# A change to a kernel

A Trainium2 kernel in raw Bass. Each change is traced through the code before it is run; then its result is given, and at the end why.

## The inputs

The reference program's inputs, by name, type and shape:

~~~text
x: float32 [8, 256, 512]
ctx_1024: float32 [8, 256, 256]
fside_BxSx2_0: float32 [8, 256, 2]
g_xattn: float32 [2]
g_ffn: float32 [2]
L0_xattn_Wq: float32 [512, 512]
L0_xattn_Wkv: float32 [256, 1024]
L0_xattn_Wout: float32 [512, 512]
L0_xattn_bout: float32 [512]
L0_ffn_w_gate: float32 [16, 512]
L0_ffn_wg: float32 [16, 512, 352]
L0_ffn_wu: float32 [16, 512, 352]
L0_ffn_wd: float32 [16, 352, 512]
L0_ffn_sg: float32 [512, 704]
L0_ffn_su: float32 [512, 704]
L0_ffn_sd: float32 [704, 512]
L1_xattn_Wq: float32 [512, 512]
L1_xattn_bq: float32 [512]
L1_xattn_Wk: float32 [256, 512]
L1_xattn_bk: float32 [512]
L1_xattn_Wv: float32 [256, 512]
L1_xattn_bv: float32 [512]
L1_xattn_Wkv_dca: float32 [256, 1024]
L1_xattn_bkv_dca: float32 [1024]
L1_xattn_qn_w: float32 [32]
L1_xattn_qn_b: float32 [32]
L1_xattn_kn_w: float32 [32]
L1_xattn_kn_b: float32 [32]
L1_xattn_kn_dca_w: float32 [32]
L1_xattn_kn_dca_b: float32 [32]
L1_xattn_Wo: float32 [512, 512]
L1_xattn_bo: float32 [512]
L1_ffn_gate_w: float32 [8, 512]
L1_ffn_W: float32 [512, 512]
L1_ffn_atoms: float32 [64, 4096]
L1_ffn_expert_atom_weights: float32 [8, 64]
L1_ffn_importance: float32 [8, 4096]
L1_ffn_mask_idx: int32 [4096]
~~~

## The kernel

This version passes the check below. Parts that the changes do not touch are left out, as marked.

~~~python
from contextlib import ExitStack
import numpy as np
import concourse.bass as bass
from concourse import mybir
F32 = mybir.dt.float32
F32R = mybir.dt.float32r
BF16 = mybir.dt.bfloat16
I32 = mybir.dt.int32
U32 = mybir.dt.uint32
ALU = mybir.AluOpType
ACT = mybir.ActivationFunctionType
AX = mybir.AxisListType
P = 128
D = 512
KD = D // P
CD = 256
KC = CD // P
B = 8
S = 256
T = B * S
NT = T // P
BT = S // P
# ... lines 23 to 32 left out
    def __init__(self, filled, freed, items, before=0):
        assert items % len(filled) == 0 and before % len(filled) == 0
        self.before = before // len(filled)
# ... lines 36 to 43 left out
def semaphores(nc, ctx, prefix):
    taken = []
    def clear():
        nc.clear_and_free_semaphores(taken)
        nc.all_engine_barrier()
    ctx.callback(clear)
    def sem(name):
        taken.append(nc.alloc_semaphore(prefix + name))
        return taken[-1]
    return sem
def r32(ap):
    return ap.bitcast(F32)
# ... lines 56 to 67 left out
        eng.scalar_tensor_tensor(out=y, in0=a, scalar=1.5, in1=y, op0=ALU.add, op1=ALU.mult).then_inc(sem, c.inc())
def layer_norm_scales(eng, sem, c, x, st, w, out, tiles=slice(0, NT)):
# ... lines 70 to 73 left out
def layer_norm_scalars(eng, sem, c, st, w, out, tiles=slice(0, NT)):
# ... lines 75 to 80 left out
    eng.scalar_tensor_tensor(out=w[1], in0=w[1], scalar=0.25, in1=w[1],
                             op0=ALU.mult, op1=ALU.mult).then_inc(sem, c.inc())
    eng.wait_ge(sem, c.now)
    eng.scalar_tensor_tensor(out=w[0], in0=w[0], scalar=1.0 / D, in1=w[1],
                             op0=ALU.mult, op1=ALU.add).then_inc(sem, c.inc())
# ... lines 86 to 90 left out
    eng.scalar_tensor_tensor(out=out[:, :, 1], in0=w[2], scalar=-0.5, in1=w[3],
                             op0=ALU.mult, op1=ALU.mult).then_inc(sem, c.inc())
# ... lines 93 to 99 left out
        self.shared = sg.shape[1] // self.I
# ... lines 101 to 124 left out
def setup(nc, core, g_xattn, g_ffn):
    with ExitStack() as ctx:
        graw = ctx.enter_context(nc.sbuf_tensor("graw", [P, 4], F32))
        sem = semaphores(nc, ctx, "su_")
# ... lines 129 to 145 left out
def split_weights(nc, name, parts, raw, sync, vector, gpsimd, scalar=None):
    with ExitStack() as ctx:
        sem = semaphores(nc, ctx, name)
        loaded, hi_done, free = [sem(f"_loaded{i}") for i in range(2)], sem("_hi"), sem("_free")
# ... lines 150 to 155 left out
        def _(eng):
            for i in range(len(parts)):
# ... lines 158 to 160 left out
                if i >= 2:
                    eng.wait_ge(free, i - 1)
# ... lines 163 to 172 left out
        def _(eng):
            gpsimd[0](eng)
            for i in range(len(parts)):
                _, hi, lo, r = views(i)
                eng.wait_ge(hi_done, i + 1)
                eng.tensor_tensor(lo, r, r32(hi), ALU.subtract).then_inc(free, 1)
            eng.wait_ge(free, len(parts))
# ... lines 180 to 183 left out
def rope_tables(nc, ctx, pos, CS):
# ... lines 185 to 190 left out
    sb = lambda name, shape, dt=F32: ctx.enter_context(nc.sbuf_tensor(name, shape, dt))
# ... lines 192 to 195 left out
    sem = semaphores(nc, ctx, "rt_")
# ... lines 197 to 217 left out
        eng.scalar_tensor_tensor(out=A, in0=U, scalar=-HI, in1=A, op0=ALU.mult, op1=ALU.add).then_inc(vdone, c.inc())
        eng.wait_ge(vdone, c.now)
        eng.scalar_tensor_tensor(out=A, in0=U, scalar=-LO, in1=A, op0=ALU.mult, op1=ALU.add).then_inc(vdone, c.inc())
# ... lines 221 to 238 left out
def rope_attention(nc, core, ctx_d, pos, Wq, Wkv, Wout, bout, gate, add_column, columns_added, split):
    H, HD = 32, 16
    R = 2 * HD
    PAIRS = H // 2
    HALF = PAIRS // 2
    QUADS = H // 4
    LEAD = 2
    OH = 8
    NO = H // OH
# ... lines 248 to 250 left out
    VW = 3 * HD
    SCALE = 1.0 / HD ** 0.5
    END = B * PAIRS
    ITEMS_AT = {-15: ("X0",), -14: (("Q0", 0, 2),), -13: (("Q0", 2, 4),), -12: ("X1", "K0"), -11: (("Q1", 0, 1),),
                -10: (("Q1", 1, 3),), -9: (("Q1", 3, 4), ("K1", 0, 1)), -8: (("K1", 1, 2), "q0a"), -7: ("k0a",),
# ... lines 256 to 262 stand in the diff
    ROTATED = ("q0", "k0", "q1", "k1")
    ROTATE_AT = {-13: 0, -12: 1, -9: 2, -8: 3}
    HIGH_AT = {-12: 0, -11: 1, -8: 2, -7: 3}
    LOW_AT = {-11: 0, -10: 1, -7: 2, -6: 3}
    COLUMN_AT = {3: 0, 7: 1, 11: 2, 15: 3}
    SPLIT_AT, NRAW, NHIGH = -6, 4, 3
    def pieces(s):
# ... lines 270 to 276 stand in the diff
        return [f[1:] for f in sorted(found, key=lambda f: f[0])]
    def items(s):
        return [(b, n) for b, n, i, j in pieces(s) if j == TERMS.get(n[0], 1)]
    def due(s, table):
        return [(b, table[s - PAIRS * b]) for b in range(B) if s - PAIRS * b in table]
    number = {}
    for s_ in range(FIRST, LAST):
# ... lines 284 to 286 left out
    with ExitStack() as ctx:
        sb = lambda name, shape, dt=F32: ctx.enter_context(nc.sbuf_tensor("a_" + name, shape, dt))
        sem = semaphores(nc, ctx, "a_")
        wq, wkv, wo = sb("wq", [P, KD, D]), sb("wkv", [P, KC, 2 * D]), sb("wo", [P, KD, D])
# ... lines 291 to 293 left out
        one, ones = sb("one", [2, P]), sb("ones", [2, P], F32R)
# ... lines 295 to 299 left out
        V = [sb(f"V{i}", [P, BT, PAIRS * VW]) for i in range(2)]
        nm = sb("nm", [P, 4, 2, BT])
        den, rec = sb("den", [P, H, BT]), sb("rec", [P, H, BT])
        Pr = sb("P", [P, NP_, BT, S])
        PT = sb("PT", [P, NPT, BT, S])
        recw, recT = sb("recw", [P, 2, BT, OH, HD]), sb("recT", [P, 2, S])
        aT = [sb(f"aT{i}", [P, NO, S]) for i in range(2)]
# ... lines 307 to 309 left out
        O = ctx.enter_context(nc.psum_tensor("a_O", [P, 512], F32))
# ... lines 311 to 321 left out
        weighted_done, rec_wide, rec_turned, att_ready = [
            sem(n) for n in ("weighted_done", "rec_wide", "rec_turned", "att_ready")]
# ... lines 324 to 330 left out
        def bank(it):
            return W[number[it] % NW_]
# ... lines 333 to 336 left out
        def is_freed(eng, it):
            eng.wait_ge(We[number[it] % NW_], number[it] // NW_ + 1)
# ... lines 339 to 351 left out
        def part(n, i):
# ... lines 353 to 361 left out
        def _(eng):
# ... lines 363 to 366 left out
            def exchange(b, i):
# ... lines 368 to 370 left out
                for r in range(0, P, HD):
                    src = r + HD if r % R == 0 else r - HD
                    eng.dma_start(r32(qS[r:r + HD, quads, :]), r32(qT[src:src + HD, quads, :])).then_inc(swapped[i], 16)
# ... lines 374 to 383 left out
            def keep_piece(i):
# ... lines 385 to 388 left out
                eng.dma_start(split.parts[s, 0, 0:n, c:c + k * m],
                              r32(phigh[0:n, i % NHIGH, 0:k * m])).then_inc(phigh_out[i % NHIGH], 16)
# ... lines 391 to 397 left out
            eng.dma_start(wo[:, :, :], kview(Wout)).then_inc(wo_in, 16)
            eng.wait_ge(bias_set, 3)
            eng.dma_start(r32(bias[1:2, :]), r32(blow[:, :])).then_inc(bias_in, 16)
# ... lines 401 to 414 left out
        def _(eng):
            eng.memset(one[:, :], 1.0).then_inc(consts, 1)
# ... lines 417 to 460 left out
        def _(eng):
# ... lines 462 to 464 left out
            eng.sem_inc(all_scales, 1)
# ... lines 466 to 470 left out
            eng.tensor_copy(ones[:, :], one[:, :]).then_inc(bias_set, 1)
# ... lines 472 to 474 left out
            eng.tensor_tensor(blow[:, :], brow[:, :], r32(bias[0:1, :]), ALU.subtract).then_inc(bias_set, 1)
# ... lines 476 to 488 left out
            def rotate(b, n):
# ... lines 490 to 504 left out
                eng.sem_inc(*freed(it))
            def low_part(b, n):
                eng.wait_ge(hi_done, 4 * b + n + 1)
                eng.tensor_tensor(part(n, 1), as_part(rot[:, n % 2, :]), part(n, 0), ALU.subtract).then_inc(lo_done, 1)
            def unit(b, n):
                filled(eng, (b, n))
                until_scored(eng, b, "ab".index(n[-1]))
                eng.tensor_copy(unit_target(n), bank((b, n))[:, :].rearrange("p (g n) -> p g n", g=QUADS // 2)
                                ).then_inc(*freed((b, n)))
            def normalise(n):
                b, o = n // NO, n % NO
                eng.wait_ge(rec_turned, n + 1)
                if b >= 2:
                    filled(eng, (b - 2, "O1"))
                eng.tensor_tensor(aT[b % 2][:, o, :], O[:, 0:S], recT[:, n % 2, :], ALU.mult).then_inc(att_ready, 1)
            def add_out(b, t):
                xx = X[:, BT * b + t, :]
                filled(eng, (b, f"O{t}"))
                eng.scalar_tensor_tensor(out=xx, in0=bank((b, f"O{t}"))[:, :], scalar=gate, in1=xx,
                                         op0=ALU.mult, op1=ALU.add).then_inc(*freed((b, f"O{t}")))
            def out_stats(b, t):
# ... lines 526 to 532 stand in the diff
                    top(s + 1, 0)
                    top(s + 1, 1)
                if 0 <= s - 1 < END:
                    turned_back(s - 1)
                if 0 <= s < END:
# ... lines 538 to 543 left out
                if s % SLOTS == 2 and SLOTS < s <= END + 2:
# ... lines 545 to 547 left out
                for b, n in items(s - 1):
                    if n[0] == "O":
                        out_stats(b, int(n[1]))
                for b, n in items(s):
                    if n[0] == "O":
                        add_out(b, int(n[1]))
            for b, n in items(LAST - 1):
                if n[0] == "O":
                    out_stats(b, int(n[1]))
        @block.scalar
        def _(eng):
            def exponentials(g, j):
                i = (2 * g + j) % NP_
                h = 2 * (g % PAIRS) + j
# ... lines 562 to 572 left out
            def turned_denominators(n):
                eng.wait_ge(weighted_done, n + 1)
                ge(eng, att_ready, n - 1)
                eng.activation(recT[:, n % 2, :], O[:, S:2 * S], ACT.Copy).then_inc(rec_turned, 1)
# ... lines 577 to 583 left out
            def high_part(b, n):
# ... lines 585 to 587 left out
                eng.activation(part(n, 0).bitcast(F32R), as_part(rot[:, n % 2, :]), ACT.Copy).then_inc(hi_done, 1)
# ... lines 589 to 619 left out
        def _(eng):
            def free(it):
                ge(eng, We[number[it] % NW_], number[it] // NW_)
            def turn(it, srcs):
                free(it)
                at = 0
# ... lines 626 to 629 left out
            def product(it, terms, i, j, with_bias=False):
                if i == 0:
                    free(it)
                last = j == len(terms)
                for k in range(i, j):
                    m = eng.matmul(bank(it)[:, :], terms[k][0], terms[k][1], start=(k == 0),
                                   stop=(k == len(terms) - 1 and not with_bias))
                if last and with_bias:
                    eng.wait_ge(bias_set, 3)
                    eng.wait_ge(bias_in, 16)
                    m = eng.matmul(bank(it)[:, :], ones[:, :], bias[:, :], start=False, stop=True)
                if last:
                    m.then_inc(Wf, 1)
            def item(b, n, i0, i1):
                it = (b, n)
                tok = lambda t: slice(t * P, (t + 1) * P)
                if n[0] == "X":
                    t = int(n[1])
                    eng.wait_ge(xn_ready, BT * b + t + 1)
                    turn(it, [xn[:, t, tok(k)] for k in range(KD)])
                if n[0] == "Q":
                    t = int(n[1])
                    is_freed(eng, (b, f"X{t}"))
                    eng.wait_ge(wq_ready, 1)
                    product(it, [(xT[:, k, tok(t)], wq[:, k, :]) for k in range(KD)], i0, i1)
                if n[0] in "KV":
# ... lines 656 to 658 left out
                    product(it, [(cT[:, k, tok(t)], wkv[:, k, i * D:(i + 1) * D]) for k in range(KC)], i0, i1)
                if n[0] in "qk":
                    i, q0 = ROTATED.index(n[0:2]), QUADS // 2 * "ab".index(n[-1])
                    eng.wait_ge(lo_done, 4 * b + i + 1)
                    hl = (hlq if n[0] == "q" else hlk)[:, i // 2]
                    turn(it, [hl[:, 4 * q:4 * q + 4, :, :].rearrange("p h s e -> p (h s e)")
# ... lines 665 to 671 stand in the diff
                b, p = g // PAIRS, g % PAIRS
                if p % HALF == 0:
                    i = "ab"[p // HALF]
                    for n in ("q0" + i, "q1" + i, "k0" + i, "k1" + i):
                        is_freed(eng, (b, n))
# ... lines 677 to 679 left out
                for t in range(BT):
                    for half, q in enumerate((qT, qS)):
# ... lines 682 to 696 left out
            def weighted(n):
                b, o = n // NO, n % NO
                if o == 0:
                    is_freed(eng, (b, "V0"))
                    is_freed(eng, (b, "V1"))
                ge(eng, att_ready, n)
# ... lines 703 to 708 left out
                for k in range(BT):
                    for odd in range(2):
                        for j in range(4):
                            h = OH * o + 2 * j + odd
                            at = (h // 2) * VW + odd * HD
# ... lines 714 to 726 left out
def chosen_part(eng, sem, c, p, n, tri, gt, eq):
    a = p.unsqueeze(2).to_broadcast([P, p.shape[1], n, n])
    b = p.unsqueeze(3).to_broadcast([P, p.shape[1], n, n])
# ... lines 730 to 732 left out
    eng.tensor_tensor(eq, eq, tri.unsqueeze(1).to_broadcast([P, p.shape[1], n, n]), ALU.mult).then_inc(sem, c.inc())
    eng.tensor_tensor(gt, a, b, ALU.is_gt).then_inc(sem, c.inc())
def expert_ffn(nc, core, w_gate, split, gate, Wq, Wk, Wv, Wkv_dca, Wo, table):
    E, K, I = w_gate.shape[1], 4, split.I
    J = 3
    TAIL = I - 2 * P
    SHARED = 2
    BLOCK = P
    DENSE = SHARED * NT
    NR = (T * K + E * (BLOCK - 1)) // BLOCK
    NU = DENSE + NR
    REGION = T
    PADS = E * REGION
# ... lines 746 to 754 left out
    CENTRE = DENSE + 48
    ENTRIES, EARLY = 26, 4
    ENTRIES_BEFORE, ENTRIES_NEXT = (32, 56, 72), 40
    KEPT = 7
    SECOND = NT + KEPT
# ... lines 760 to 770 stand in the diff
            eng.wait_ge(sem, n)
    def turns(v):
        return v + 1 if v < NT else NT if v < SECOND else v + 1 - KEPT
    def row(v):
        return (turns(v) - 1) % XR
    xn_rows = nc.dram_tensor("b_xn_rows", [T + BLOCK, D], F32, kind="Internal").ap()
    y_rows = nc.dram_tensor("b_y_rows", [T + BLOCK, D], F32, kind="Internal").ap()
    core.xn_rows, core.y_rows = xn_rows, y_rows
    slots = nc.dram_tensor("b_slots", [PADS + BLOCK, 2], F32, kind="Internal").ap()
    with ExitStack() as ctx:
        sb = lambda n, shape, dt=F32: ctx.enter_context(nc.sbuf_tensor("b_" + n, shape, dt))
        sem = semaphores(nc, ctx, "b_")
# ... lines 783 to 793 left out
        mraw, mhigh = sb("mraw", [P, MROWS, ME]), sb("mhigh", [P, ME, MROWS], F32R)
        zero = r32(mhigh[:, 0:D // MROWS, :]).rearrange("p e r -> p (e r)")
# ... lines 796 to 799 left out
        late_low = nc.alloc_sbuf_tensor_at("b_late_low", [P, ME, MROWS], F32, offset=nc.sbuf_base - 4 * GT * E * E)
        early_low = ysb[:, 0:ME * MROWS // D, :].rearrange("p a d -> p (a d)").rearrange("p (e r) -> p e r", e=ME)
# ... lines 802 to 872 left out
        def _(eng):
# ... lines 874 to 893 left out
            def routed_ready(s):
                loaded(eng, s)
                eng.sem_inc(routed_in, 1)
# ... lines 897 to 907 left out
            def entries(r):
                ge(eng, entry_in[r % ENT], 16 * (r // ENT))
                at = eng.value_load(plan_i[0:1, 2, r:r + 1], min_val=0, max_val=PADS)
                eng.dma_start(entry[:, r, :], slots[bass.ds(at, BLOCK), :]).then_inc(entry_in[r % ENT], 16)
# ... lines 912 to 978 left out
        def _(eng):
            for i in range(NW):
                for w in (wh, wl):
                    eng.memset(r32(w[:, i, GATE + UP + 2 * D:RAW]), 0.0).then_inc(cleared, 1)
# ... lines 983 to 1016 left out
            def add_rows(v):
                r = v - DENSE
                if r:
                    prior = eng.value_load(plan_i[0:1, 3, r:r + 1], min_val=16, max_val=16 * NR)
                    eng.wait_ge(y_sent[1 - r % 2], prior)
                    eng.sem_inc(others_added, 1)
# ... lines 1023 to 1044 left out
        def _(eng):
            def turn_tokens(v):
# ... lines 1047 to 1050 left out
                else:
                    eng.wait_ge(x_got[row(v)], 16 * ((v - DENSE) // XR + 1))
# ... lines 1053 to 1149 left out
        def _(eng):
            def copy_out(v):
                r = v - DENSE
                if r == 0:
                    eng.wait_ge(y_free, DENSE)
                    eng.wait_ge(low_out, 16 * MDENSE)
# ... lines 1156 to 1189 left out
            def keep_high(i):
                eng.wait_ge(mhigh_done, 2 * (i + 1))
                eng.dma_start(kept(0, i), r32(mhigh[:, :, :])).then_inc(high_out, 16)
# ... lines 1193 to 1225 left out
            eng.wait_ge(high_out, 16 * MAPS)
            eng.wait_ge(low_out, 16 * MAPS)
        @block.vector
        def _(eng):
# ... lines 1230 to 1242 left out
            def tokens_low(v):
# ... lines 1244 to 1247 left out
                eng.tensor_tensor(low.rearrange("p k n -> p (k n)"), XT[:, :],
                                  r32(high).rearrange("p k n -> p (k n)"), ALU.subtract).then_inc(x_lo, 1)
            def acts_low(v):
                eng.wait_ge(a_hi, v + 1)
                ge(eng, y_done, v - 1)
                eng.tensor_tensor(al[:, v % 2, :], AT[:, 0:J * P], r32(ah[:, v % 2, :]), ALU.subtract).then_inc(a_lo, 1)
            def map_low(i, h):
# ... lines 1255 to 1257 left out
                eng.tensor_tensor(mlow(i)[:, :, rows], mraw[:, rows, :].rearrange("p r e -> p e r"),
                                  r32(mhigh[:, :, rows]), ALU.subtract).then_inc(mlow_done, 1)
# ... lines 1260 to 1314 left out
            def places(g):
# ... lines 1316 to 1330 left out
                eng.sem_inc(counts_used, 1)
                eng.sem_inc(ent_ready, 1)
            def make_plan():
# ... lines 1334 to 1346 left out
                eng.tensor_scalar(end_i[:, :], end[0:1, :], float(DENSE), None, ALU.add).then_inc(vseq, c.inc())
# ... lines 1348 to 1444 left out
def normed_attention(nc, core, weights, ctx_d, bq, bk, bv, bkv_dca, qn_w, qn_b, kn_w, kn_b,
                     kn_dca_w, kn_dca_b, bo_d, gate):
    H, HD = 16, 32
# ... lines 1448 to 1451 left out
    PAIRS = H // 2
    HALF = PAIRS // 2
    LEAD = 2
    QH = 4
    NQ = H // QH
    NP_, NPT = 6, 6
    NW_ = 3
    SCALE = 1.0 / HD ** 0.5
    END = B * PAIRS
# ... lines 1461 to 1472 stand in the diff
    NORMED = ("q0", "q1", "k1", "k0")
    SQUARED_AT = {-15: 0, -14: 1, -13: 2, -12: 3}
    SUMMED_AT = {-14: 0, -13: 1, -12: 2, -11: 3}
# ... lines 1476 to 1478 left out
    def items(s):
        found = []
        for b in range(B):
            for at, named in ITEMS_AT.items():
                if b < B - 1 or at < PAIRS:
                    found += [(b, n) for n in named if at + PAIRS * b - EARLIER.get((b, n), 0) == s]
            if b == B - 1:
                found += [(b, n) for n in LAST_AT.get(s - PAIRS * b, ())]
        found += [(0, n) for n in DCA_AT.get(s, ())]
        return [i for i in found if i[1][0] in "qk"] + [i for i in found if i[1][0] not in "qk"]
    def due(s, table):
        return [(b, table[s - PAIRS * b]) for b in range(B) if s - PAIRS * b in table]
    number = {}
    for s_ in range(FIRST, LAST):
        for it_ in items(s_):
            number[it_] = len(number)
# ... lines 1495 to 1500 stand in the diff
        mean = sb("mean", [4, 2 * H])
        bias = sb("bias", [P, 4, D], F32R)
        main_row = sb("main_row", [4, BT + 1, P])
# ... lines 1504 to 1513 left out
        q4, k4 = [sb(n, [P, 2, PAIRS, S], F32R) for n in ("q4", "k4")]
# ... lines 1515 to 1518 left out
        Pr = sb("P", [P, NP_, BT, S])
# ... lines 1520 to 1524 left out
        aT = [sb(f"aT{i}", [P, NQ, S]) for i in range(2)]
# ... lines 1526 to 1528 left out
        O = ctx.enter_context(nc.psum_tensor("c_O", [P, 512], F32))
# ... lines 1530 to 1544 left out
        weighted_done, rec_wide, rec_turned, att_ready = [
            sem(n) for n in ("weighted_done", "rec_wide", "rec_turned", "att_ready")]
        x_kept = sem("x_kept")
        core.x_rows = nc.dram_tensor("c_x_rows", [NT * P, D], F32, kind="Internal").ap()
        block = ctx.enter_context(nc.Block())
        X = core.Xa
        def bank(it):
            return W[number[it] % NW_]
# ... lines 1553 to 1556 left out
        def is_freed(eng, it):
            eng.wait_ge(We[number[it] % NW_], number[it] // NW_ + 1)
# ... lines 1559 to 1572 left out
        def part(n, i):
# ... lines 1574 to 1580 left out
        def _(eng):
            def context(b):
                if b >= 2:
                    filled(eng, (b - 2, "V0"))
# ... lines 1585 to 1587 left out
            def keep_sums(b):
                for t in range(BT):
                    is_freed(eng, (b, f"O{t}"))
                eng.dma_start(core.x_rows[b * S:(b + 1) * S, :].rearrange("(t p) d -> p t d", p=P),
                              X[:, BT * b:BT * (b + 1), :]).then_inc(x_kept, 16)
            def spread_out(b, n, i):
                for t in range(BT):
                    is_freed(eng, (b, f"{n}{t}" + "ab"[i]))
                until_scored(eng, b, i)
                pairs = slice(HALF * i, HALF * (i + 1))
                for j in range(2 if (b, n, i) != (0, "k", 0) else 1):
                    if n == "q":
                        for r in (0, R):
                            eng.dma_start(r32(q4[r:r + R, j, pairs, :]),
                                          r32(qT[R * j:R * (j + 1), :, :])).then_inc(copied["q"], 16)
                    else:
                        for r in range(0, P, HD):
# ... lines 1605 to 1610 stand in the diff
                eng.dma_start(cen[MT:P, 2, :], dca[DCA * b:DCA * (b + 1), 0, :]).then_inc(dca_k_in, 16)
            def dca_values(b):
                ge(eng, weighted_done, NQ * (b - 1))
                is_freed(eng, (0, "F"))
# ... lines 1615 to 1617 left out
            for b in range(B):
# ... lines 1619 to 1622 left out
            for r, src, kind in pieces:
                eng.dma_start(brow[r:r + 2, kind, :], src.partition_broadcast(2)).then_inc(rows_in, 16)
            for half, b_ in enumerate((bk, bv)):
# ... lines 1626 to 1631 left out
            for b in range(2, B):
                eng.dma_start(X[:, BT * b:BT * (b + 1), :], kept(b)).then_inc(x_rest, 16)
            for c, (a, b_) in enumerate(((qn_w, qn_b), (kn_w, kn_b))):
                for i, v in enumerate((a, b_)):
                    eng.dma_start(lnc[:, c, i, :], v.partition_broadcast(P)).then_inc(ln_in, 16)
            for i, (v, d) in enumerate(((kn_w, kn_dca_w), (kn_b, kn_dca_b))):
                eng.dma_start(lnc[0:MT, 2, i, :], v.partition_broadcast(MT)).then_inc(ln_in, 16)
                eng.dma_start(lnc[MT:P, 2, i, :], d.partition_broadcast(DCA)).then_inc(ln_in, 16)
            for s in range(FIRST, LAST):
                for b in range(B):
                    if b and s == (SECOND_CONTEXT if b == 1 else PAIRS * b + CONTEXT):
                        context(b)
                for b, n in items(s):
                    if n == "K1":
                        dca_keys(b)
                    if n == "V1":
# ... lines 1648 to 1653 stand in the diff
            eng.wait_ge(x_kept, 16 * (B - 1))
        @block.gpsimd
        def _(eng):
# ... lines 1657 to 1660 left out
            eng.memset(r32(flags[:, :, :]), 0.0).then_inc(consts, 1)
            eng.memset(r32(bias[:, :, :]), 0.0).then_inc(consts, 1)
# ... lines 1663 to 1722 left out
        def _(eng):
# ... lines 1724 to 1739 left out
            eng.sem_inc(first_scales, 1)
            one = lambda i: core.ident[0:4, i:i + 1]
            eng.scalar_tensor_tensor(out=low_row[:, :], in0=one(1), scalar=-1.0, in1=one(3),
                                     op0=ALU.mult, op1=ALU.subtract).then_inc(vseq, c.inc())
            eng.tensor_tensor(second_row[:, :], one(2), one(3), ALU.add).then_inc(vseq, c.inc())
# ... lines 1745 to 1759 left out
            eng.sem_inc(all_scales, 1)
# ... lines 1761 to 1790 left out
            def over_spread(b):
# ... lines 1792 to 1797 left out
                eng.sem_inc(spread, 1)
# ... lines 1799 to 1810 left out
            def low_part(b, n):
                eng.wait_ge(hi_done, 4 * b + n + 1)
                eng.tensor_tensor(part(n, 1), as_part(cen[:, n, :]), part(n, 0), ALU.subtract).then_inc(lo_done, 1)
            def unit(b, n):
                filled(eng, (b, n))
                until_copied(eng, n, halves(b, "ab".index(n[-1])))
                eng.tensor_copy(unit_target(n), bank((b, n))[:, :].rearrange("p (g n) -> p g n", g=HALF)
                                ).then_inc(*freed((b, n)))
            def normalise(n):
                b, q = n // NQ, n % NQ
                eng.wait_ge(rec_turned, n + 1)
                if b >= 2:
                    filled(eng, (b - 2, "O1"))
                eng.tensor_tensor(aT[b % 2][:, q, :], O[:, 0:S], recT[:, n % 2, :], ALU.mult).then_inc(att_ready, 1)
            def add_out(b, t):
                xx = X[:, BT * b + t, :]
                filled(eng, (b, f"O{t}"))
                eng.scalar_tensor_tensor(out=xx, in0=bank((b, f"O{t}"))[:, :], scalar=gate, in1=xx,
                                         op0=ALU.mult, op1=ALU.add).then_inc(*freed((b, f"O{t}")))
            def out_stats(b, t):
# ... lines 1831 to 1837 stand in the diff
                    top(s + 1, 0)
                    top(s + 1, 1)
                if 0 <= s - 1 < END:
# ... lines 1841 to 1844 left out
                if s % 2 == 0 and 4 <= s <= END + 2:
# ... lines 1846 to 1848 left out
                for b in range(B):
                    if s - PAIRS * b == SPREAD:
# ... lines 1851 to 1856 left out
                if s in STATS_AT:
                    eng.wait_ge(x_rest, 16 * (B - 2))
                    for t in range(STATS_AT[s], STATS_AT[s] + 4):
                        eng.bn_stats(st[:, t, :], X[:, t, :]).then_inc(vseq, c.inc())
                if s == SCALES:
# ... lines 1862 to 1864 left out
                    eng.sem_inc(all_scales, 1)
                for b, n in items(s - 1):
                    if n[0] == "O":
# ... lines 1868 to 1877 left out
        def _(eng):
# ... lines 1879 to 1897 left out
            def turned_denominators(n):
                eng.wait_ge(weighted_done, n + 1)
                ge(eng, att_ready, n - 1)
                eng.activation(recT[:, n % 2, :], O[:, S:2 * S], ACT.Copy).then_inc(rec_turned, 1)
            def dca_rows(n):
                filled(eng, (0, n))
                eng.activation(dca[:, "EF".index(n), :], bank((0, n))[:, :], ACT.Copy).then_inc(*freed((0, n)))
# ... lines 1905 to 1911 left out
            def deviations(b, n):
# ... lines 1913 to 1916 left out
                eng.activation(cen[0:rows, i, :], bank((b, n))[0:rows, :], ACT.Copy).then_inc(cen_done, 1)
                eng.wait_ge(cen_done, 4 * b + i + 1)
                eng.sem_inc(We[number[b, n] % NW_], 1)
            def high_part(b, n):
# ... lines 1921 to 1924 left out
                eng.activation(part(n, 0).bitcast(F32R), as_part(cen[:, n, :]), ACT.Copy).then_inc(hi_done, 1)
# ... lines 1926 to 1930 left out
            def second_keys():
                for t in range(BT):
                    is_freed(eng, (0, f"k{t}a"))
                for r in range(0, P, HD):
                    src = R + (HD if r >= R else 0)
                    eng.dma_start(r32(k4[r:r + HD, 1, 0:HALF, :]), r32(kT[src:src + HD, :, :])).then_inc(copied["k"], 16)
# ... lines 1937 to 1942 left out
            for s in range(FIRST, LAST):
                if 0 <= s - 1 < END:
                    turned_back(s - 1)
                if 0 <= s + 1 < END:
                    exponentials(s + 1, 0)
                    exponentials(s + 1, 1)
                if s % 2 == 0 and 4 <= s <= END + 2:
# ... lines 1950 to 1966 left out
        def _(eng):
            def free(it):
                ge(eng, We[number[it] % NW_], number[it] // NW_)
            def turn(it, srcs):
                free(it)
                at = 0
                for s_ in srcs:
# ... lines 1974 to 1985 stand in the diff
                return wkv[:, k, :].rearrange("p (h s e) -> p s h e", s=2, e=HD)[:, i]
            def item(b, n):
                it = (b, n)
                tok = lambda t: slice(t * P, (t + 1) * P)
                if n[0] == "X":
                    t = int(n[1])
                    eng.wait_ge(xn_ready, BT * b + t + 1)
                    turn(it, [xn[:, t, tok(k)] for k in range(KD)])
                if n[0] == "Q":
                    t = int(n[1])
                    is_freed(eng, (b, f"X{t}"))
                    product(it, [(xT[:, k, tok(t)], wq[:, k, :]) for k in range(KD)], 0, 0)
                if n[0] in "EF":
                    i = "EF".index(n)
                    eng.wait_ge(dctx_in, 16 * B)
                    product(it, [(dcT[:, k, :], wdc[:, k, i * D:(i + 1) * D]) for k in range(KC)], DCA_TILE, 1 + i)
                if n[0] in "KV":
                    t, i = int(n[1]), "KV".index(n[0])
                    eng.wait_ge(ctx_loaded[b % 2], 16 * (b // 2 + 1))
                    product(it, [(cT[b % 2][:, k, tok(t)], side(k, i)) for k in range(KC)], t, 1 + i)
# ... lines 2006 to 2013 left out
                    turn(it, [hlk[:, i - 2, 2 * p:2 * p + 2, :, :].rearrange("p h s e -> p (h s e)")
                              for p in range(p0, p0 + HALF)])
# ... lines 2016 to 2022 stand in the diff
                    for n in "qk":
                        until_copied(eng, n, halves(b, p // HALF) + 1)
# ... lines 2025 to 2040 left out
            def weighted(n):
                b, q = n // NQ, n % NQ
                o = O
                if q == 0:
                    is_freed(eng, (b, "V0"))
                    is_freed(eng, (b, "V1"))
                    eng.wait_ge(dca_v_in, 16 * (b + 1))
                ge(eng, att_ready, n)
# ... lines 2049 to 2057 left out
                        m = eng.matmul(o[HD * j:HD * (j + 1), 0:S], V[b % 2][:, k, h * HD:(h + 1) * HD],
                                       PT[:, (QH * n + j) % NPT, k, :], start=(k == 0), stop=(k == BT - 1))
                m.then_inc(weighted_done, 1)
# ... lines 2061 to 2066 stand in the diff
                    turn_exponentials(s)
                if 0 <= s + LEAD < END:
                    scores(s + LEAD)
def add_column(eng, core, table, scattered, c):
    if c:
        eng.wait_ge(scattered, 16 * c)
    eng.indirect_dma_start(out=table, out_offset=bass.IndirectOffsetOnAxis(ap=core.place_rows[:, c:c + 1], axis=0),
                           in_=core.place_sums[:, c, :], in_offset=None, compute_op=ALU.add).then_inc(scattered, 16)
def scatter_tables(nc, core, x, W, atoms, eaw, importance, mask_idx, table):
    E, A = eaw.shape
    NS = mask_idx.shape[0]
    C = NS // P
    H = D
    NP = 3
    NW = 512
    with ExitStack() as ctx:
        sb = lambda n, shape, dt=F32: ctx.enter_context(nc.sbuf_tensor("st_" + n, shape, dt))
        sem = semaphores(nc, ctx, "st_")
# ... lines 2085 to 2117 left out
        def _(eng):
# ... lines 2119 to 2128 left out
            eng.dma_start(table[H * H:H * H + NS, :].rearrange("(p r) e -> p (r e)", p=P), zeros[:, :]).then_inc(zeroed, 16)
# ... lines 2130 to 2252 left out
def routed_maps(nc, core, gate_w, table, out):
    E, K = gate_w.shape[1], 2
    BLOCK = P
    NR = (T * K + E * (BLOCK - 1)) // BLOCK
    PICKS = K * NT
    GT = 4
    NG = NT // GT
    RING, WIDE = 6, 8
    AHEAD = 4
    HOME = NT - BT
# ... lines 2263 to 2269 stand in the diff
    assert NR <= 64 and BLOCK == P
    def ge(eng, sem, n):
        if n > 0:
            eng.wait_ge(sem, n)
    xn_rows = core.xn_rows
    y_rows = nc.dram_tensor("d_y_rows", [K * T + NR * BLOCK, D], F32, kind="Internal").ap()
    with ExitStack() as ctx:
# ... lines 2277 to 2286 stand in the diff
        xs = sb("xs", [P, BT, D])
        xT = sb("xT", [P, WIDE, KD, P])
        xT_at = nc.sbuf_base - 4 * WIDE * D
        codes = shared("codes", [P, PICKS, CODES, NR], BF16, xT_at)
        place = shared("place", [P, PICKS, BLOCK], BF16, xT_at + 4 * 4 * D)
        unit_parts = shared("unit_parts", [P, 2, 2, KD, P], F32R, xT_at)
        back = shared("back", [P, GT, D], F32, xT_at + 4 * 4 * D)
# ... lines 2294 to 2303 left out
        first_i, first = sb("first_i", [P, E], I32), sb("first", [P, E])
# ... lines 2305 to 2313 left out
        at, at_k, at_i = sb("at", [P, NT, E]), sb("at_k", [P, PICKS]), sb("at_i", [P, PICKS], I32)
# ... lines 2315 to 2336 left out
        gw_in, maps_in, maps_ready = sem("gw_in"), [sem(f"maps_in{e}") for e in range(E)], sem("maps_ready")
# ... lines 2338 to 2364 left out
        def sums_of(t):
            for first, n, a in SUMS:
                if first <= t < first + n:
                    return a[:, t - first, :]
            return core.Xa[:, t, :]
        @block.sync
# ... lines 2371 to 2378 stand in the diff
            eng.dma_start(gwT[:, :, 0:E], gate_w.rearrange("(k p) e -> p k e", p=P)).then_inc(gw_in, 16)
            maps_of(0)
# ... lines 2381 to 2391 stand in the diff
            eng.wait_ge(y_done, SUMS_AFTER)
            for first, n, a in SUMS:
                eng.dma_start(a, core.x_rows[first * P:(first + n) * P, :].rearrange("(t p) d -> p t d", p=P)
# ... lines 2395 to 2449 left out
        def _(eng):
# ... lines 2451 to 2502 left out
            def maps(r):
                e = eng.value_load(plan_i[0:1, 0, r:r + 1], min_val=0, max_val=E - 1)
                if r < FIRST_LOADED:
                    needed = eng.value_load(plan_i[0:1, 1, r:r + 1], min_val=1, max_val=E)
                    eng.wait_ge(maps_ready, needed)
                if r == FIRST_LOADED:
                    eng.wait_ge(maps_ready, E)
# ... lines 2510 to 2573 left out
        def _(eng):
# ... lines 2575 to 2606 left out
            def places():
# ... lines 2608 to 2621 left out
                eng.tensor_tensor(sel[:, :, :, :], oh[:, :, :, :],
                                  at[:, :, :].unsqueeze(1).to_broadcast([P, K, NT, E]), ALU.mult).then_inc(vseq, c.inc())
# ... lines 2624 to 2659 left out
            def make_plan():
# ... lines 2661 to 2670 left out
                eng.sem_inc(plan_known, 1)
# ... lines 2672 to 2715 left out
            eng.tensor_copy(first[:, :], first_i[:, :]).then_inc(vseq, c.inc())
# ... lines 2717 to 2742 left out
def program(nc, x, ctx_1024, fside_BxSx2_0, g_xattn, g_ffn, *args):
    attn0, ffn0, attn1, ffn1, out = args[0:4], args[4:11], args[11:27], args[27:33], args[33]
    gate_w, W, atoms, atom_weights, importance, mask_idx = ffn1
    core = Core()
    core.maps = nc.dram_tensor("maps", [2, atom_weights.shape[0], P, KD, D], F32, kind="Internal").ap()
    table = nc.dram_tensor("table", [D * D + mask_idx.shape[0], atom_weights.shape[0]], F32, kind="Internal").ap()
    with ExitStack() as ctx:
        core.X = ctx.enter_context(nc.sbuf_tensor("X", [P, NT, D], F32))
        core.X_at = nc.sbuf_base - 4 * NT * D
        core.ident = ctx.enter_context(nc.sbuf_tensor("ident", [P, P], F32))
        core.gates = ctx.enter_context(nc.sbuf_tensor("gates", [P, 4], F32))
        core.st = ctx.enter_context(nc.sbuf_tensor("st", [P, NT, 6], F32))
        core.lnsc = ctx.enter_context(nc.sbuf_tensor("lnsc", [P, NT, 2], F32))
        setup(nc, core, g_xattn, g_ffn)
        with ExitStack() as c2:
            places = mask_idx.shape[0] // P
            core.place_sums = c2.enter_context(nc.sbuf_tensor("place_sums", [P, places, atom_weights.shape[0]], F32))
            core.place_rows = c2.enter_context(nc.sbuf_tensor("place_rows", [P, places], U32))
            scattered = semaphores(nc, c2, "")("scattered")
            scatter_tables(nc, core, x, W, atoms, atom_weights, importance, mask_idx, table)
            split = Split(nc, *ffn0[1:])
# ... lines 2764 to 2769 stand in the diff
        core.Xa_at = nc.sbuf_base - 4 * NT * D
        normed_attention(nc, core, core.X, ctx_1024, bq, bk, bv, bkv_dca, *norms, bo, core.gates[:, 1:2])
        routed_maps(nc, core, gate_w, table, out)
# ... lines 2773 to 2778 left out
def kernel(**inputs):
# ... lines 2780 to 2783 left out
    for name in _INS:
# ... lines 2785 to 2791 left out
        args.append(nc.dram_tensor(f"in_{name}", a.shape, mybir.dt.from_np(a.dtype), kind="ExternalInput").ap())
    out = nc.dram_tensor("out", (B, S, D), F32, kind="ExternalOutput").ap()
# ... lines 2794 to 2796 left out
~~~

## The check

Each version is built for the chip and then run in the instruction-level simulator with its race detector on. The run must end, and the outputs must be finite and agree with the reference within bounds. A version can fail by a data race, a semaphore race, a deadlock, NaN or inf, wrong values, a read of memory that it has not written, or a refusal by the build. The simulator fills memory that was never written with NaN and refuses most reads of bytes that still belong to an earlier tile.

## Change 1, to the kernel above

~~~diff
--- before.py
+++ after.py
@@ -256,7 +256,9 @@
                 -6: ("V0",), -5: ("q1a", "V1"), -4: ("k1a",), -2: ("q0b",), -1: ("q1b",), 0: ("k0b",),
                 2: ("k1b",), 28: (("O0", 0, 1),), 29: (("O0", 1, 2),), 30: (("O0", 2, 4),),
                 31: (("O1", 0, 2),), 32: (("O1", 2, 4),)}
-    LAST_AT = {19: ("O0",), 20: ("O1",)}
+    LAST_BUT_ONE_AT = {20: (("O0", 0, 2),), 21: (("O0", 2, 4),), 22: (("O1", 0, 2),), 23: (("O1", 2, 4),)}
+    LAST_AT = {8: (("O0", 0, 1), ("O1", 0, 1)), 12: (("O0", 1, 2), ("O1", 1, 2)), 16: (("O0", 2, 3), ("O1", 2, 3)),
+               19: (("O0", 3, 4), ("O1", 3, 4))}
     TERMS = {"Q": KD, "K": KC, "V": KC, "O": KD}
     FIRST, LAST = -21, END + 5
     TOKENS, CONTEXT = -21, -20
@@ -270,7 +272,8 @@
         found = []
         for b in range(B):
             at = s - PAIRS * b
-            named = ITEMS_AT.get(at, ()) if b < B - 1 or at < PAIRS else LAST_AT.get(at, ())
+            table = ITEMS_AT if b < B - 2 or at < min(LAST_AT) else LAST_BUT_ONE_AT if b < B - 1 else LAST_AT
+            named = table.get(at, ())
             for n in named:
                 n, i, j = (n, 0, TERMS.get(n[0], 1)) if isinstance(n, str) else n
                 found.append((0 if i else 1 if n[0] in "qk" else 2, b, n, i, j))
@@ -526,7 +529,7 @@
                 is_freed(eng, (b, f"O{t}"))
                 eng.bn_stats(core.st[:, BT * b + t, :], X[:, BT * b + t, :]).then_inc(vseq, c.inc())
             for s in range(FIRST, LAST):
-                if s == LAST - 2:
+                if s == LAST - 4:
                     eng.wait_ge(vseq, c.now)
                     layer_norm_scalars(eng, vseq, c, core.st, llw, core.lnsc, slice(0, NT - BT))
                 if 0 <= s + 1 < END:
@@ -665,7 +668,7 @@
                               for q in range(q0, q0 + QUADS // 2)])
                 if n[0] == "O":
                     t = int(n[1])
-                    eng.wait_ge(att_ready, NO * (b + 1))
+                    eng.wait_ge(att_ready, NO * b + i1)
                     eng.wait_ge(wo_in, 16)
                     product(it, [(aT[b % 2][:, k, tok(t)], wo[:, k, :]) for k in range(KD)], i0, i1, with_bias=True)
             def scores(g):
@@ -760,11 +763,10 @@
     ME, MROWS, MHALF = table.shape[1], 128, 64
     MP = D // MROWS
     MAPS = KD * MP
-    MDENSE, DENSE_STEP, MSTEP = 4, 8, 6
-    MAP_AT = {2 + DENSE_STEP * i if i < MDENSE else DENSE + 2 + MSTEP * (i - MDENSE): i for i in range(MAPS)}
+    MDENSE, MSENT = 1, DENSE - 3
+    MAP_AT = {2 if i < MDENSE else MSENT + (NU - 6 - MSENT) * (i - 1) // (MAPS - 2): i for i in range(MAPS)}
     HALF_AT = {u + h: (i, h) for u, i in MAP_AT.items() for h in range(MROWS // MHALF)}
     assert len(HALF_AT) == 2 * MAPS and max(MAP_AT) + 3 <= NU and MROWS == 2 * MHALF
-    assert 2 + DENSE_STEP * (MDENSE - 1) + 3 < DENSE
     assert split.shared == SHARED and 0 < TAIL <= P and K == 4 and NR <= P
     def ge(eng, sem, n):
         if n > 0:
@@ -1461,12 +1463,15 @@
     ITEMS_AT = {-17: ("X0", "X1"), -16: ("Q0",), -15: ("Q1",), -14: ("K1",), -13: ("K0",),
                 -6: ("q0a", "q1a"), -5: ("k1a",), -4: ("k0a", "V1"), -2: ("q0b", "q1b"),
                 -1: ("k1b", "V0"), 0: ("k0b",), 13: ("O0",), 14: ("O1",)}
-    LAST_AT = {11: ("O0",), 12: ("O1",)}
+    LAST_AT = {11: ("O0", "O1")}
+    LAST_TERMS_AT = {8: (0, 2), 10: (2, 3)}
+    LAST_TERMS = 3
     DCA_AT = {-16: ("E",), -15: ("F",)}
     DCA_TILE = 2
     EARLIER = {(0, "k1a"): 1, (0, "k0a"): 1, (1, "X0"): 3, (1, "X1"): 3}
     COPIES = {"q": 4, "k": 8}
     FIRST, LAST = -20, END + 5
+    ME, EARLY = core.maps.shape[1], (1, 2)
     TOKENS, CONTEXT, SPREAD = -20, -16, -11
     SECOND_CONTEXT, SECOND_TOKENS = -16, -11
     STATS_AT, SCALES = {-14: 4, -13: 8, -6: 12}, -6
@@ -1495,6 +1500,9 @@
     with ExitStack() as ctx:
         sb = lambda name, shape, dt=F32: ctx.enter_context(nc.sbuf_tensor("c_" + name, shape, dt))
         sem = semaphores(nc, ctx, "c_")
+        core.Mh_at = nc.sbuf_base
+        core.Mh = nc.alloc_sbuf_tensor_at("Mh", [P, KD, ME, D], F32R, offset=core.Mh_at)
+        core.Ml03 = nc.alloc_sbuf_tensor_at("Ml03", [P, 2, ME, D], F32R, offset=core.X_at)
         wq, wo = weights[:, 0:4, :], weights[:, 12:16, :]
         wkv, wdc = [weights[:, i:i + 4, :].rearrange("p (k s) d -> p k (s d)", k=KC) for i in (4, 8)]
         lnsc, st, llw = sb("lnsc", [P, NT, 2]), sb("st", [P, NT, 6]), sb("llw", [P, 5, NT])
@@ -1605,6 +1613,13 @@
                             src = R * j + (HD if r >= R else 0)
                             eng.dma_start(r32(k4[r:r + HD, j, pairs, :]),
                                           r32(kT[src:src + HD, :, :])).then_inc(copied["k"], 16)
+            def early_maps():
+                for n in ("V0", "V1", "k0b", "k1b", "q0b", "q1b"):
+                    is_freed(eng, (B - 1, n))
+                side_of = lambda part, k: core.maps[part, :, :, k, :].rearrange("e p n -> p e n")
+                eng.dma_start(r32(core.Ml03[:, 0, :, :]), side_of(1, 0)).then_inc(core.early_in, 16)
+                for k in EARLY:
+                    eng.dma_start(r32(core.Mh[:, k, :, :]), side_of(0, k)).then_inc(core.early_in, 16)
             def dca_keys(b):
                 ge(eng, lo_done, 4 * (b - 1) + 3)
                 is_freed(eng, (0, "E"))
@@ -1648,6 +1663,8 @@
                         dca_values(b)
                     if n[0:2] in ("q1", "k0"):
                         spread_out(b, n[0], "ab".index(n[-1]))
+                if s == END - PAIRS + 1:
+                    early_maps()
                 for b, n in items(s - 1):
                     if n == "O1" and b < B - 1:
                         keep_sums(b)
@@ -1831,7 +1848,7 @@
                 is_freed(eng, (b, f"O{t}"))
                 eng.bn_stats(core.st[:, BT * b + t, :], X[:, BT * b + t, :]).then_inc(vseq, c.inc())
             for s in range(FIRST, LAST):
-                if s == LAST - 2:
+                if s == LAST - 4:
                     eng.wait_ge(vseq, c.now)
                     layer_norm_scalars(eng, vseq, c, core.st, llw, core.lnsc, slice(0, NT - BT))
                 if 0 <= s + 1 < END:
@@ -1974,12 +1991,12 @@
                     m = eng.transpose(bank(it)[:, at:at + P], s_, core.ident[:, :])
                     at += P
                 m.then_inc(Wf, 1)
-            def product(it, terms, tile, kind):
-                free(it)
-                n = 0
-                for lhs, rhs in terms:
-                    eng.matmul(bank(it)[:, :], lhs, rhs, start=(n == 0), stop=False)
-                    n += 1
+            def product(it, terms, tile, kind, done=0):
+                if not done:
+                    free(it)
+                for n, (lhs, rhs) in enumerate(terms):
+                    if n >= done:
+                        eng.matmul(bank(it)[:, :], lhs, rhs, start=(n == 0), stop=False)
                 eng.wait_ge(bias_set, 3)
                 eng.matmul(bank(it)[:, :], flags[:, tile, :], bias[:, kind, :], start=False, stop=True).then_inc(Wf, 1)
             def side(k, i):
@@ -2016,7 +2033,17 @@
                 if n[0] == "O":
                     t = int(n[1])
                     eng.wait_ge(att_ready, NQ * (b + 1))
-                    product(it, [(aT[b % 2][:, k, tok(t)], wo[:, k, :]) for k in range(KD)], 0, 3)
+                    product(it, out_terms(b, t), 0, 3, LAST_TERMS if b == B - 1 else 0)
+            def out_terms(b, t):
+                return [(aT[b % 2][:, k, t * P:(t + 1) * P], wo[:, k, :]) for k in range(KD)]
+            def begin_last(t, first, last):
+                it = (B - 1, f"O{t}")
+                if first == 0:
+                    free(it)
+                eng.wait_ge(att_ready, NQ * (B - 1) + last)
+                for k, (lhs, rhs) in enumerate(out_terms(B - 1, t)):
+                    if first <= k < last:
+                        eng.matmul(bank(it)[:, :], lhs, rhs, start=(k == 0), stop=False)
             def scores(g):
                 b, p = g // PAIRS, g % PAIRS
                 if p % HALF == 0:
@@ -2061,6 +2088,9 @@
             for s in range(FIRST, LAST):
                 for b, n in items(s):
                     item(b, n)
+                if s - PAIRS * (B - 1) in LAST_TERMS_AT:
+                    for t in range(BT):
+                        begin_last(t, *LAST_TERMS_AT[s - PAIRS * (B - 1)])
                 if s % 2 == 1 and 3 <= s <= END + 1:
                     weighted((s - 3) // 2)
                 if 0 <= s < END:
@@ -2263,7 +2293,7 @@
     COLS = 32
     CHUNK = PICKS // 4
     FIRST_LOADED = 8
-    LOADS = 4
+    LOADS, IN_FLIGHT = 4, 3
     SUMS_AFTER = 12
     CONSTS = 14
     CODES, PARTS = 2, 3
@@ -2277,10 +2307,11 @@
         sb = lambda n, shape, dt=F32: ctx.enter_context(nc.sbuf_tensor("d_" + n, shape, dt))
         sem = semaphores(nc, ctx, "d_")
         shared = lambda n, shape, dt, at: nc.alloc_sbuf_tensor_at("d_" + n, shape, dt, offset=at)
-        Mh = sb("Mh", [P, KD, E, D], F32R)
+        assert core.Mh_at == nc.sbuf_base
+        sb("Mh_room", [P, KD, E, D])
+        Mh, Ml03 = core.Mh, core.Ml03
         chosen = shared("chosen", [P, E * KD, D], F32, nc.sbuf_base - 4 * E * KD * D)
         Ml12 = sb("Ml12", [P, 2, E, D], F32R)
-        Ml03 = shared("Ml03", [P, 2, E, D], F32R, core.X_at)
         Ml = [Ml03[:, 0], Ml12[:, 0], Ml12[:, 1], Ml03[:, 1]]
         lnsc, lw = core.lnsc, sb("lw", [P, 5, NT])
         xg = core.Xa[:, 0:RING, :]
@@ -2371,8 +2402,8 @@
         def _(eng):
             def maps_of(e):
                 one = lambda part, k, n: core.maps[part, e, :, k:k + n, :]
-                eng.dma_start(r32(Mh[:, :, e, :]), one(0, 0, KD)).then_inc(maps_in[e], 16)
-                eng.dma_start(r32(Ml03[:, 0, e, :]), one(1, 0, 1).rearrange("p k n -> p (k n)")).then_inc(maps_in[e], 16)
+                for k in (0, 3):
+                    eng.dma_start(r32(Mh[:, k, e, :]), one(0, k, 1).rearrange("p k n -> p (k n)")).then_inc(maps_in[e], 16)
                 eng.dma_start(r32(Ml12[:, :, e, :]), one(1, 1, 2)).then_inc(maps_in[e], 16)
                 eng.dma_start(r32(Ml03[:, 1, e, :]), one(1, 3, 1).rearrange("p k n -> p (k n)")).then_inc(maps_in[e], 16)
             eng.wait_ge(gw_cleared, 1)
@@ -2381,11 +2412,13 @@
             for t in range(NT):
                 eng.wait_ge(xn_ready, t + 1)
                 eng.dma_start(xn_rows[t * P:(t + 1) * P, :], normal(t)).then_inc(xn_kept, 16)
-            for e in range(1, E):
-                maps_of(e)
-            for e in range(E):
-                eng.wait_ge(maps_in[e], 16 * LOADS)
-                eng.sem_inc(maps_ready, 1)
+            eng.wait_ge(core.early_in, 3 * 16)
+            for e in range(1, E + IN_FLIGHT):
+                if e < E:
+                    maps_of(e)
+                if e >= IN_FLIGHT:
+                    eng.wait_ge(maps_in[e - IN_FLIGHT], 16 * LOADS)
+                    eng.sem_inc(maps_ready, 1)
             eng.wait_ge(turned, NT)
             eng.wait_ge(xn_kept, 16 * NT)
             eng.wait_ge(entry_done, 1)
@@ -2764,6 +2797,7 @@
             rope_attention(nc, core, ctx_1024, fside_BxSx2_0, *attn0, core.gates[:, 0:1],
                            lambda eng, c: add_column(eng, core, table, scattered, c),
                            lambda eng: eng.wait_ge(scattered, 16 * places), split)
+        core.early_in = semaphores(nc, ctx, "")("early_in")
         Wq, bq, Wk, bk, Wv, bv, Wkv_dca, bkv_dca, *norms, Wo, bo = attn1
         expert_ffn(nc, core, ffn0[0], split, core.gates[:, 2:3], Wq, Wk, Wv, Wkv_dca, Wo, table)
         core.Xa = ctx.enter_context(nc.sbuf_tensor("Xa", [P, NT, D], F32))
~~~

### Trace

1. Hunks in the order of the diff.
- `rope_attention` tables: batches 6 and 7 get new positions for `O0`/`O1`. This touches banks `W`, `Wf`, `We` and `aT`.
- `pieces`: picks one of three tables.
- Vector loop: the LayerNorm scalars move from `LAST - 2` to `LAST - 4`.
- PE `O` item: waits for `NO * b + i1`.
- `expert_ffn`: new `MAP_AT`, with `MDENSE` 1 and `MSENT` 29.
- `normed_attention`: `LAST_AT`, `LAST_TERMS_AT`, `product(..., done)`, `begin_last`, scalars at `LAST - 4`.
- New `core.Mh` and `core.Ml03` placed over `c_` memory and `core.X`; `early_maps` makes three DMAs on `core.early_in`.
- `routed_maps`: `Mh_room`, new `maps_of`, new order of loads.
- `program`: `early_in` allocated.

2. Rope tables. PAIRS = 16, NO = 4, END = 128, LAST = 133. Normalise is guarded by `s % SLOTS == 2 and SLOTS < s <= END + 2`. The last is n = 31 at s = 130, and with 4 pairs per n the rule is s = 4n + 6. Batch 7 starts at 112, so n = 28..31 fall at offsets 6, 10, 14, 18. The pieces at 8, 12, 16, 19 wait for 29, 30, 31, 32. Each needed normalise stands at an earlier step. Batch 6 pieces at 20..23 come after its offset 18.

3. Are terms lost or doubled? Batch 7 below offset 8 takes `ITEMS_AT`, whose last early entry is 2. Batch 6 below 8 does the same, and its old entries 28..32 are replaced by 20..23. `O0` and `O1` each cover 0..4 in both tables. `TERMS["O"]` is 4, so `items` names batch 7's tiles only at offset 19, both at s = 131, in order `O0`, `O1` because the sort is stable.

4. Can two open groups share a bank? The final order is k1b(7), O0(6), O1(6), O0(7), O1(7). Consecutive numbers modulo `NW_` give O0(7) and O1(7) different banks for any `NW_` of 2 or more. The rope `NW_` is left out. With 3, O1(7) needs O0(6) evacuated, finished by PE at 117 and added at 117, well before 120. `start=(k == 0)` occurs once per bank. No other item is issued from 120 to 131, so `Wf` still counts in number order.

5. `aT` reuse: normalise of batch 7 waits for `filled(eng, (b - 2, "O1"))`, O1(5), at s = 80 + 32 = 112, before 118. Batch 6 uses the other buffer. The weaker wait `NO * b + i1` covers exactly the columns k < i1 that are read.

6. Scalars at s = 129 read statistics of tiles 0..13. O1(6) is added at 119 and its statistics come at 120. `eng.wait_ge(vseq, c.now)` covers them. Batch 7 statistics fall at s = 132, inside the loop. `items(LAST - 1)` is empty, so nothing is repeated.

7. `MAP_AT`. DENSE = 32, MAPS = 4 * 4 = 16. Map 0 is at 2, map 1 at 29, map 15 at 29 + (NU - 35) = NU - 6. `max + 3 <= NU` holds. E is 16, so NR = 10224 // 128 = 79, NU = 111, and the spacing is 76/14, at least 5, so the halves do not collide. `copy_out(DENSE)` waits for `low_out` of 16 * 1, which now matches the only map said to be early.

8. Map 1 now goes to `late_low` instead of the `ysb` part. `late_low` lies on the last `4 * GT * E * E` bytes allocated, apparently routing scratch. Is that scratch dead? Map 1 starts at 29, while `ENTRIES, EARLY = 26, 4` suggests the plan-driven loads start near 26, after routing. The routing schedule and `map_low` waits are left out, so this remains a modest open risk. No printed line contradicts it.

9. Normed tables. PAIRS = 8, END = 64, LAST = 69. Weighted n is at s = 2n + 3, normalise at 2n + 4. For batch 7, base 56, normalise is at offsets 4, 6, 8, 10. `begin_last` at 8 waits for 30 (normalise at 6), at 10 for 31 (at 8), and the item at 11 for 32 (at 10). All are earlier steps, so no cycle forms.

10. `product` with `done=3`: `free` is skipped, terms 0..2 are skipped, k = 3 goes with `start=(n == 0)` false, then the bias matmul stops the group. `begin_last` opened k = 0 after `free(it)`, for both tiles. O0(7) follows k0b(7) in its bank, and O1(7) follows O0(6), issued at 61; `NW_` is 3. PE starts them at 64. The groups are in different banks, so one start clears nothing of the other, by the Trainium skill on PSUM (the zero region is one bank). Ordinary batches pass 0 and keep the full sequence.

11. Scalars at s = 65 need O1(6), item at 62, statistics at 63. Both last tiles are added at 67 with statistics at 68. This closes on `LAST = 69`.

12. `Ml03` over `core.X`. `weights` is `core.X`; wq is rows 0..3, wkv 4..7, wdc 8..11, wo 12..15. `Ml03[:, 0]` covers ME rows, 0..7 if ME is 8. The early DMA writes only part 0. Are wq and wkv dead? The last wkv reader is V0(7) at offset -1. `early_maps` waits for `is_freed` of V0 and V1, and PE matmuls complete in program order, so Q and K reads are finished. wo is in side 1, loaded only in the next function.

13. `Mh` over `c_` buffers. With ME = 8 one k slice is 16 KiB, so `EARLY` 1 and 2 take bytes 16384..49151 from the base. lnsc, st, llw, mean, bias, main_row take 128 + 384 + 320 + 128 + 8192 + 1536 = 10688 bytes and lie in k = 0, not written early. Next come the ten left-out lines, then q4 and k4, 16384 bytes each. q4 is still read by scores at s = 57, so it must start at or above 49152. The hidden declarations (xn, xT, cT, cen, hlq, hlk and others) can fill about 37 KiB, but the total cannot be formed.

14. Would qT or kT in that range race? `early_maps` waits for the banks of q0b..k1b, but not for `copied`, and the spread DMAs read qT/kT. DMAs on one queue are not ordered by issue, as the Trainium skill says in its DMA page. Whether qT/kT lie there is left out. This is the main doubt. The waits do cover every PE reader of hl, xT and cT.

15. Does `early_maps` block? At s = 57 it waits for k0b(7), item at 56 with its unit on the scalar engine. Later sync work is `keep_sums(6)` at 63, which nothing in between needs.

16. DRAM source: `core.maps` is complete, since `expert_ffn` ends with `high_out` and `low_out` at 16 * MAPS. `"e p n -> p e n"` gives [128, ME, 512], equal to the destinations. Partition stays in dim 0.

17. `early_in`: three DMAs give 48, and sync waits for `3 * 16` before any `maps_ready`. It belongs to the outer stack, so the `c_` clear does not touch it. `Mh_room` keeps the bytes and the assert holds because `Mh_at` is taken before any `c_` allocation and those are released.

18. `maps_of`: k = 0, k = 3, Ml12, Ml03 side 1 make four DMAs, equal to `LOADS`. With k = 1, 2 and Ml03 side 0 early, every slice is written once. The loop for e up to E + 2 waits for maps 0..E-1 and increments `maps_ready` E times. Each expert has its own semaphore.

19. Weighing: all printed schedules and counts close. What stays open is the layout in steps 13 and 14 and the scratch under `late_low`, either of which would be a data race. The riskiest new access is the DMA into `core.Mh[:, k]` during the last batch, guarded by `is_freed(eng, (B - 1, n))`. The forecast is a pass.

Verdict before the run: it passes the check (chance of passing: 70 in 100).

### Result

The version passed the check. It also gave the right result on a Trainium2 chip.

## Why change 1 passed

A near version read memory that it had not written, or went out of bounds:

~~~text
RuntimeError: Attempt to read data for sbuf tensor d_Ml03_38642 (id: 177) accessed memory that's potentially conflicting with
  - c_early_low_31366 (line 1505, 
~~~

From that version to this one:

~~~diff
--- before.py
+++ after.py
@@ -1501,7 +1501,7 @@
         sb = lambda name, shape, dt=F32: ctx.enter_context(nc.sbuf_tensor("c_" + name, shape, dt))
         sem = semaphores(nc, ctx, "c_")
-        core.early_at = nc.sbuf_base + 4 * EARLY[0] * ME * D
-        early_high = nc.alloc_sbuf_tensor_at("c_early_high", [P, len(EARLY), ME, D], F32, offset=core.early_at)
-        early_low = nc.alloc_sbuf_tensor_at("c_early_low", [P, ME, D], F32, offset=core.X_at)
+        core.Mh_at = nc.sbuf_base
+        core.Mh = nc.alloc_sbuf_tensor_at("Mh", [P, KD, ME, D], F32R, offset=core.Mh_at)
+        core.Ml03 = nc.alloc_sbuf_tensor_at("Ml03", [P, 2, ME, D], F32R, offset=core.X_at)
         wq, wo = weights[:, 0:4, :], weights[:, 12:16, :]
         wkv, wdc = [weights[:, i:i + 4, :].rearrange("p (k s) d -> p k (s d)", k=KC) for i in (4, 8)]
@@ -1618,7 +1618,7 @@
                     is_freed(eng, (B - 1, n))
                 side_of = lambda part, k: core.maps[part, :, :, k, :].rearrange("e p n -> p e n")
-                eng.dma_start(early_low[:, :, :], side_of(1, 0)).then_inc(core.early_in, 16)
-                for i, k in enumerate(EARLY):
-                    eng.dma_start(early_high[:, i, :, :], side_of(0, k)).then_inc(core.early_in, 16)
+                eng.dma_start(r32(core.Ml03[:, 0, :, :]), side_of(1, 0)).then_inc(core.early_in, 16)
+                for k in EARLY:
+                    eng.dma_start(r32(core.Mh[:, k, :, :]), side_of(0, k)).then_inc(core.early_in, 16)
             def dca_keys(b):
                 ge(eng, lo_done, 4 * (b - 1) + 3)
@@ -2308,9 +2308,9 @@
         sem = semaphores(nc, ctx, "d_")
         shared = lambda n, shape, dt, at: nc.alloc_sbuf_tensor_at("d_" + n, shape, dt, offset=at)
-        Mh = sb("Mh", [P, KD, E, D], F32R)
-        assert core.early_at == nc.sbuf_base - 4 * 3 * E * D
+        assert core.Mh_at == nc.sbuf_base
+        sb("Mh_room", [P, KD, E, D])
+        Mh, Ml03 = core.Mh, core.Ml03
         chosen = shared("chosen", [P, E * KD, D], F32, nc.sbuf_base - 4 * E * KD * D)
         Ml12 = sb("Ml12", [P, 2, E, D], F32R)
-        Ml03 = shared("Ml03", [P, 2, E, D], F32R, core.X_at)
         Ml = [Ml03[:, 0], Ml12[:, 0], Ml12[:, 1], Ml03[:, 1]]
         lnsc, lw = core.lnsc, sb("lw", [P, 5, NT])
~~~

The easiest place to break is the hand-over between functions. Three early DMAs fill bytes during `normed_attention` that `routed_maps` reads later. The version declares the tensors once, `core.Mh = nc.alloc_sbuf_tensor_at("Mh", ...)` and `core.Ml03 = nc.alloc_sbuf_tensor_at("Ml03", ...)`, writes through `r32(core.Ml03[:, 0, :, :])` and `r32(core.Mh[:, k, :, :])`, and reads through `Mh, Ml03 = core.Mh, core.Ml03`. `sb("Mh_room", [P, KD, E, D])` only reserves the place, and `assert core.Mh_at == nc.sbuf_base` ties the two addresses.

The near version wrote the same bytes through `c_early_low` at `core.X_at` and read them through a new `shared("Ml03", ...)` at `core.X_at`. Its message, cut short as printed, names that pair: the read of `d_Ml03_38642` touched memory that potentially conflicts with `c_early_low_31366`. The deciding rule comes from the message and the check: the simulator refuses most reads of bytes that still belong to another tensor. `c_early_high` against `d_Mh` would likely be refused too; not run.

The order is kept by `eng.wait_ge(core.early_in, 3 * 16)` before the first increment of `maps_ready`, and by the `is_freed(eng, (B - 1, n))` waits before the overwriting DMAs. Near version on the chip: not run; its addresses agree, so likely only the checker objects.

The trace in hindsight. The forecast was right. Steps 12, 17 and 18 carry it: dead `weights` rows under part 0, `early_in` reaching 48 in the outer stack, and four loads per expert. Their counts recompute, as do the schedules in steps 2 to 6 and 9 to 11. 

The gap is in steps 16 and 17. They check shapes, `Mh_room` and the assert, yet not that writer and reader use one tensor, which is what the near version broke.

Step 8 (map 1 in `late_low`) and steps 13 and 14 (place of `q4`, `qT`, `kT`) rest on left-out lines, and step 12 on ME = 8. The passing run with the race detector settles these doubts for the simulator; on the chip only the right result is known.

To carry over. When a change prefetches into SBUF for a later function, check that the early write and the later read go through the same declared tensor, not two tensors placed at one offset. Then check that a wait on the full DMA count precedes the read.
